# A change to a kernel

A Trainium2 kernel in Tile for eight cores. Each change is traced through the code before it is run; then its result is given, and at the end why.

## The inputs

From the reference program:

~~~python
kernel_name = 'mk_flamingo_gated_d1_seqx_r4_4d35fd'
~~~

The reference program's inputs, by name, type and shape, before any split over the cores:

~~~text
x: bfloat16 [16, 128, 512]
ctx_2048: bfloat16 [16, 128, 512]
g_xattn: bfloat16 [1]
g_ffn: bfloat16 [1]
L0_ffn_w_router: bfloat16 [512, 16]
L0_ffn_w_gate: bfloat16 [16, 512, 256]
L0_ffn_w_up: bfloat16 [16, 512, 256]
L0_ffn_w_down: bfloat16 [16, 256, 512]
L0_ffn_w_sh_gate: bfloat16 [512, 1408]
L0_ffn_w_sh_up: bfloat16 [512, 1408]
L0_ffn_w_sh_down: bfloat16 [1408, 512]
L0_ffn_w_sh_expert_gate: bfloat16 [512, 1]
~~~

## The kernel

This version passes the check below.

~~~python
import concourse.bass as bass
import concourse.tile as tile
from concourse import mybir
from concourse.libnrt import PhysicalAddress, get_dma_mask_from_physical, logical_to_physical_core_id
from concourse.masks import make_identity
BF = mybir.dt.bfloat16
F32 = mybir.dt.float32
I32 = mybir.dt.int32
ALU = mybir.AluOpType
ACT = mybir.ActivationFunctionType
GROUP = [list(range(8))]
NB, P, M = 2, 128, 512
E, F, SF = 16, 256, 1408
KT = 4
NSF = SF // 128
EPS = 1e-5
HM = 256
C = 96
NT = E * C // 128
ORDER = [4 * q + k for q in range(E // 4) for k in (3, 0, 1, 2)]
SAFE = 72.0
T = NB * P
MAGIC = 0x5F3759DF - (2 << 23)
def input_shard_spec():
    ax = ("core_a", "core_b", "hbm")
    return {"x": (ax, None, None), "ctx_2048": (ax, None, None)}
def kernel(tc, ins, outs):
    nc = tc.nc
    out = outs[0]
    mult, add, sub = ALU.mult, ALU.add, ALU.subtract
    with (
        tc.sbuf_pool(name="wts", bufs=1) as wp,
        tc.sbuf_pool(name="cst", bufs=1) as cp,
        tc.sbuf_pool(name="work", bufs=2) as kp,
        tc.psum_pool(name="ps", bufs=1) as pp,
        tc.manual_schedule(engines={mybir.EngineType.PE}),
    ):
        cnt = [0]
        def flat(ap):
            return ap.rearrange("p o m -> p (o m)")
        def bank(i, shape, dt=F32):
            cnt[0] += 1
            return pp.tile(shape, dt, name=f"bk{cnt[0]}", offset=2048 * i)
        xa = cp.tile([P, NB, M], BF, name="xa")
        x_sb = [xa[:, b] for b in range(NB)]
        c_sb = [cp.tile([P, M], BF, name=f"c{b}") for b in range(NB)]
        gates = cp.tile([P, 2], BF, name="gates")
        wr = cp.tile([P, KT, 17], BF, name="wr")
        for b in range(NB):
            nc.sync.dma_start(out=x_sb[b], in_=ins["x"][b])
            nc.scalar.dma_start(out=c_sb[b][:], in_=ins["ctx_2048"][b])
        nc.sync.dma_start(out=gates[:, 0:1], in_=ins["g_xattn"].rearrange("(o k) -> o k", o=1).broadcast_to([P, 1]))
        nc.sync.dma_start(out=gates[:, 1:2], in_=ins["g_ffn"].rearrange("(o k) -> o k", o=1).broadcast_to([P, 1]))
        nc.sync.dma_start(out=wr[:, :, 0:16], in_=ins["L0_ffn_w_router"].rearrange("(k p) e -> p k e", p=P))
        nc.sync.dma_start(out=wr[:, :, 16:17], in_=ins["L0_ffn_w_sh_expert_gate"].rearrange("(k p) e -> p k e", p=P),
                          allow_slow_non_contiguous=True)
        wsgu = wp.tile([P, 2, KT, SF], BF, name="wsgu", tag="wsgu")
        wsd = wp.tile([P, NSF, M], BF, name="wsd", tag="wsd")
        nc.sync.dma_start(out=wsgu[:, 0], in_=ins["L0_ffn_w_sh_gate"].rearrange("(k p) f -> p k f", p=P))
        nc.sync.dma_start(out=wsgu[:, 1], in_=ins["L0_ffn_w_sh_up"].rearrange("(k p) f -> p k f", p=P))
        nc.sync.dma_start(out=wsd[:], in_=ins["L0_ffn_w_sh_down"].rearrange("(k p) f -> p k f", p=P))
        wg = wp.tile([P, E, KT, F], BF, name="wg")
        wu = wp.tile([P, E, KT, F], BF, name="wu")
        wd = wp.tile([P, E, 2, M], BF, name="wd")
        for e in ORDER:
            nc.sync.dma_start(out=wg[:, e], in_=ins["L0_ffn_w_gate"][e].rearrange("(k p) f -> p k f", p=P))
            nc.sync.dma_start(out=wu[:, e], in_=ins["L0_ffn_w_up"][e].rearrange("(k p) f -> p k f", p=P))
            nc.sync.dma_start(out=wd[:, e], in_=ins["L0_ffn_w_down"][e].rearrange("(k p) f -> p k f", p=P))
        warm = cp.tile([P, 1], F32, name="warm")
        nc.vector.memset(warm[:], 0.0)
        nc.scalar.activation(warm[:], warm[:], ACT.Tanh)
        pidx = cp.tile([P, 1], I32, name="pidx")
        nc.gpsimd.iota(pidx[:], [[0, 1]], base=0, channel_multiplier=1)
        pbit = cp.tile([P, 1], I32, name="pbit")
        nc.vector.tensor_scalar(pbit[:], pidx[:], 16, None, op0=ALU.bitwise_and)
        masks = cp.tile([P, 2], F32, name="masks")
        mask = [masks[:, p:p + 1] for p in range(2)]
        nc.vector.tensor_scalar(mask[1], pbit[:], 1.0 / 16, None, op0=mult)
        lead = [nc.vector.tensor_scalar(mask[0], pbit[:], -1.0 / 16, 1.0, op0=mult, op1=add)]
        nhalf = cp.tile([P, 1], F32, name="nhalf")
        nc.gpsimd.memset(nhalf[:], -0.5)
        onea = cp.tile([P, 2, 32], BF, name="onea")
        ones = [onea[:, p] for p in range(2)]
        vta = cp.tile([P, 2, NB, KT, 4, 32], BF, name="vta")
        vt = [[vta[:, p, b] for p in range(2)] for b in range(NB)]
        ident = cp.tile([P, P], BF, name="ident")
        make_identity(nc, ident[:])
        for p in range(2):
            nc.gpsimd.memset(ones[p], 0.0)
            nc.gpsimd.memset(ones[p][:, 16 * p:16 * p + 16], 1.0)
        for p in range(2):
            nc.gpsimd.memset(vt[0][p], 0.0)
        tg = cp.tile([P, 2], F32, name="tg")
        tgh = cp.tile([P, 1], F32, name="tgh")
        pows = []
        def rsqrt(var, tag):
            ve = kp.tile([P, 1], F32, name="ve" + tag)
            nc.vector.tensor_scalar(ve[:], var, EPS, None, op0=add)
            rs = kp.tile([P, 1], F32, name="rs" + tag)
            pows.append(nc.gpsimd.tensor_tensor(rs[:], ve[:], nhalf[:], op=ALU.pow))
            return rs
        qa = cp.tile([P, NB, M], BF, name="qa")
        q = [qa[:, b] for b in range(NB)]
        kma = cp.tile([P, 2, NB, M], BF, name="kma")
        km = [[kma[:, p, b] for p in range(2)] for b in range(NB)]
        kone = [None]
        def behind(inst, other):
            tc.add_manual_dep(inst.ins, other.ins.name,
                              mybir.DependencyInfo(mybir.DependencyClass.NoSync, mybir.DependencyReason.DATA),
                              reason="order of the queue")
        def prep(b):
            st = kp.tile([P, 6], F32, name="sta")
            first = nc.vector.bn_stats(st[:], x_sb[b])
            behind(first, lead[0])
            mv = kp.tile([P, 2], F32, name="mva")
            nc.vector.bn_aggr(mv[:], st[:])
            rs = rsqrt(mv[:, 1:2], "a")
            k0 = nc.vector.tensor_scalar(km[b][0], c_sb[b][:], mask[0], None, op0=mult)
            lead[0] = nc.vector.tensor_scalar(q[b], x_sb[b], mv[:, 0:1], rs[:], op0=sub, op1=mult)
            behind(k0, first if b == 0 else lead[0])
            k1 = nc.vector.tensor_scalar(km[b][1], c_sb[b][:], mask[1], None, op0=mult)
            behind(k1, lead[0])
            kone[0] = k1
        def vprep(b):
            tp = bank(7, [P, KT, 4, 32], BF)
            for n in range(KT):
                nc.tensor.transpose(tp[:, n].rearrange("p a b -> p (a b)"), c_sb[b][:, n * P:(n + 1) * P], ident[:])
            for p in range(2):
                lead[0] = nc.vector.tensor_copy(vt[b][p][:, :, :, 16 * p:16 * p + 16], tp[:, :, :, 16 * p:16 * p + 16])
                behind(lead[0], kone[0])
        x1a = cp.tile([P, NB, M], F32, name="x1a")
        x1 = [x1a[:, b] for b in range(NB)]
        xna = cp.tile([P, NB, M], BF, name="xna")
        xn = [xna[:, b] for b in range(NB)]
        xnT = cp.tile([P, KT, T], BF, name="xnT")
        sta = cp.tile([P, NB, 2, 6], F32, name="sta2")
        ok = cp.tile([1, 1], I32, name="ok")
        okf = cp.tile([1, 1], F32, name="okf")
        hblk = cp.tile([P, 8], BF, name="hblk")
        bq = cp.tile([P, NB, 2], F32, name="bq")
        def bounds(b):
            for j, t in enumerate((q[b], c_sb[b][:])):
                behind(nc.vector.tensor_reduce(bq[:, b, j:j + 1], t, axis=mybir.AxisListType.X, op=ALU.max,
                                               apply_absolute_value=True), kone[0])
        def decide(bk):
            pr = kp.tile([P, NB], BF, name="bpr")
            nc.vector.scalar_tensor_tensor(pr[:], bq[:, :, 0], 0.25, bq[:, :, 1], op0=mult, op1=mult)
            ps = bank(bk, [1, NB, 8])
            for b in range(NB):
                nc.tensor.matmul(ps[:, b], lhsT=pr[:, b:b + 1], rhs=hblk[:], start=True, stop=True)
            mx = kp.tile([1, 1], F32, name="bmx")
            nc.vector.tensor_reduce(mx[:], ps[:].rearrange("p a b -> p (a b)"), axis=mybir.AxisListType.X, op=ALU.max)
            nc.vector.tensor_scalar(okf[:], mx[:], SAFE, None, op0=ALU.is_le)
            nc.vector.tensor_copy(ok[:], okf[:])
        pairs = [(b, h, p, n) for b in range(NB) for h in range(2) for p in range(2) for n in range(2)]
        sbank = [0]
        exps = []
        def emit_s(pr):
            b, h, p, npair = pr
            res = []
            for gp in range(2):
                ps = bank(2 * (sbank[0] % 3), [P, 2, M])
                sbank[0] += 1
                for n2 in range(2):
                    n = 2 * npair + n2
                    for j in range(2):
                        g = 2 * gp + j
                        nc.tensor.matmul(ps[:, j, n2 * HM:(n2 + 1) * HM],
                                         lhsT=km[b][p][32 * g:32 * g + 32, n * P:(n + 1) * P],
                                         rhs=q[b][32 * g:32 * g + 32, h * HM:(h + 1) * HM], start=True, stop=True)
                pt = kp.tile([P, 2, M], BF, name="pt", tag="pt", bufs=4)[:]
                exps.append(nc.scalar.activation(pt, ps[:], ACT.Exp, scale=0.25))
                res.append(pt)
            return res
        ab = {}
        def emit_pv(pr, pts):
            b, h, p, npair = pr
            if p == 0 and npair == 0:
                ab[0] = bank(6, [P, 2, HM])
            for k in (1, 0):
                for n2 in range(2):
                    n = 2 * npair + n2
                    for g in range(4):
                        w = vt[b][p][:, n, g, :] if k == 0 else ones[p]
                        nc.tensor.matmul(ab[0][32 * g:32 * g + 32, k, :], lhsT=w,
                                         rhs=pts[g // 2][:, g % 2, n2 * HM:(n2 + 1) * HM],
                                         start=(k == 1 and p == 0 and n == 0), stop=(p == 1 and n == KT - 1),
                                         tile_position=(0, 32 * g), skip_group_check=True)
        def post_half(b, h):
            cols = slice(h * HM, (h + 1) * HM)
            post_core([ab[0][:, k] for k in range(2)], x_sb[b][:, cols], x1[b][:, cols], sta[:, b, h], b == NB - 1 and h == 1)
        def post_core(acc, xc, x1c, stc, last):
            if last:
                o, sm = acc
            else:
                sb = kp.tile([P, 2, HM], F32, name="sb", bufs=1)
                nc.vector.tensor_copy(sb[:], ab[0][:])
                o, sm = sb[:, 0], sb[:, 1]
            tt = kp.tile([P, HM], F32, name="tt", tag="tt", bufs=1)
            nc.vector.transpose(tt[:], sm)
            rc = kp.tile([P, 8, 2], F32, name="rc")
            nc.vector.reciprocal(rc[:], tt[:].rearrange("p (b s r) -> p b s r", b=8, s=2)[:, :, :, 0])
            r2 = kp.tile([P, 8, 2, 16], F32, name="r2", tag="r2", bufs=1)
            nc.vector.tensor_scalar(r2[:], rc[:].unsqueeze(3).broadcast_to([P, 8, 2, 16]), tg[:, 0:1], None, op0=mult)
            rr = kp.tile([P, HM], F32, name="rr", tag="tt", bufs=1)
            nc.vector.transpose(rr[:], r2[:].rearrange("p b s r -> p (b s r)"))
            on = kp.tile([P, HM], F32, name="on", tag="r2", bufs=1)
            nc.vector.tensor_tensor(on[:], o, rr[:], op=mult)
            nc.vector.tensor_tensor(x1c, on[:], xc, op=add)
            nc.vector.bn_stats(stc, x1c)
        done = {}
        def post_norm(b):
            done[b] = norm_core(sta[:, b], x1[b], xn[b])
        def norm_core(st, x1b, xnb):
            mv = kp.tile([P, 2], F32, name="mvf")
            aggr = nc.vector.bn_aggr(mv[:], st)
            rs = rsqrt(mv[:, 1:2], "f")
            return aggr, nc.vector.tensor_scalar(xnb, x1b, mv[:, 0:1], rs[:], op0=sub, op1=mult)
        def post_tr(b, bk):
            tr_core([xn[b][:, k * P:(k + 1) * P] for k in range(KT)], xnT[:, :, b * P:(b + 1) * P], bk)
        def tr_core(xk, xt, bk):
            tp = bank(bk, [P, KT, P], BF)
            for k in range(KT):
                nc.tensor.transpose(tp[:, k], xk[k], ident[:])
            nc.vector.tensor_copy(xt, tp[:])
        comba = cp.tile([P, NB, E], BF, name="comba")
        comb = [comba[:, b] for b in range(NB)]
        msk = [cp.tile([P, E], BF, name=f"msk{b}") for b in range(NB)]
        pma = cp.tile([P, NB, E], BF, name="pma")
        pms = [pma[:, b] for b in range(NB)]
        good = cp.tile([1, 1], I32, name="good")
        G = [cp.tile([P, NT, P], BF, name=f"G{b}") for b in range(NB)]
        Gw = [cp.tile([P, NT, P], BF, name=f"Gw{b}") for b in range(NB)]
        GT = cp.tile([P, NB, NT, P], BF, name="GT")
        def parts(t):
            t4 = t[:].rearrange("p (q k) c -> p q k c", q=4)
            return t4[:, :, :, 0:C], t4[:, :, :, C:P]
        def spread(v):
            v4 = v.rearrange("p (q k) -> p q k", q=4)
            return (v4[:, :, 0:3].unsqueeze(3).broadcast_to([P, 4, 3, C]),
                    v4[:, :, 3:4].unsqueeze(3).broadcast_to([P, 4, 3, 32]))
        def slots(b, e):
            q, k = divmod(e, 4)
            return G[b][:, 3 * q + k, 0:C] if k < 3 else G[b][:, 3 * q:3 * q + 3, C:P]
        gatea = cp.tile([P, NB], F32, name="gatea")
        gate = [gatea[:, b:b + 1] for b in range(NB)]
        def router(b, bk):
            return route_core([xnT[:, k, b * P:(b + 1) * P] for k in range(KT)], msk[b][:], comb[b], gate[b], bk)
        def route_core(xt, mskb, combb, gateb, bk):
            lg = bank(bk, [P, 17])
            for k in range(KT):
                nc.tensor.matmul(lg[:], lhsT=xt[k], rhs=wr[:, k, :], start=k == 0, stop=k == KT - 1)
            ls = kp.tile([P, 17], F32, name="ls")
            nc.vector.tensor_copy(ls[:], lg[:])
            m8 = kp.tile([P, 8], F32, name="m8")
            nc.vector.max(m8[:], ls[:, 0:16])
            nc.vector.tensor_scalar(mskb, ls[:, 0:16], m8[:, 3:4], None, op0=ALU.is_ge)
            nm = kp.tile([P, 1], F32, name="nm")
            nc.vector.tensor_scalar(nm[:], m8[:, 0:1], -1.0, None, op0=mult)
            ex = kp.tile([P, 16], F32, name="ex")
            nc.scalar.activation(ex[:], ls[:, 0:16], ACT.Exp, bias=nm[:])
            th = kp.tile([P, 1], F32, name="th")
            nc.scalar.activation(th[:], ls[:, 16:17], ACT.Tanh, scale=0.5)
            def weights():
                em = kp.tile([P, 16], F32, name="em")
                es = kp.tile([P, 1], F32, name="es")
                nc.vector.scalar_tensor_tensor(em[:], ls[:, 0:16], m8[:, 3:4], ex[:], op0=ALU.is_ge, op1=mult, accum_out=es[:])
                er = kp.tile([P, 1], F32, name="er")
                nc.vector.reciprocal(er[:], es[:])
                nc.vector.tensor_scalar(combb, em[:], er[:], tgh[:], op0=mult, op1=mult)
                g1 = kp.tile([P, 1], F32, name="g1")
                nc.vector.tensor_scalar(g1[:], th[:], 1.0, 0.5, op0=add, op1=mult)
                nc.vector.tensor_scalar(gateb, g1[:], tgh[:], None, op0=mult)
            return weights
        def positions(b, bk):
            ps2 = bank(bk, [P, 2 * E])
            ps = ps2[:, 0:E]
            nc.tensor.matmul(ps, lhsT=ustr[:], rhs=msk[b][:], start=True, stop=b == 0)
            if b == 1:
                nc.tensor.matmul(ps, lhsT=uall[:], rhs=msk[0][:], start=False, stop=True)
                for b2 in range(NB):
                    nc.tensor.matmul(ps2[0:1, E:2 * E], lhsT=uall[:, 0:1], rhs=msk[b2][:], start=b2 == 0, stop=b2 == 1)
            pm = pms[b]
            nc.vector.scalar_tensor_tensor(pm, msk[b][:], -128.0, ps, op0=mult, op1=add)
            if b == 1:
                cm = kp.tile([1, 1], F32, name="cm")
                nc.vector.tensor_reduce(cm[:], ps2[0:1, E:2 * E], axis=mybir.AxisListType.X, op=ALU.max)
                nc.vector.tensor_scalar(good[:], cm[:], float(C), okf[:], op0=ALU.is_le, op1=mult)
            at = (iot[:].unsqueeze(1).unsqueeze(1).broadcast_to([P, 4, 3, C]),
                  iot[:].rearrange("p (k c) -> p k c", k=3).unsqueeze(1).broadcast_to([P, 4, 3, 32]))
            def onehot(q, n):
                r = slice(q, q + n)
                return [nc.vector.tensor_tensor(o[:, r], v[:, r], i[:, r], op=ALU.is_equal)
                        for o, v, i in zip(parts(G[b]), spread(pm), at)]
            return onehot
        def weigh(b, q, n):
            r = slice(q, q + n)
            return [nc.gpsimd.tensor_tensor(o[:, r], g[:, r], v[:, r], op=mult)
                    for o, g, v in zip(parts(Gw[b]), parts(G[b]), spread(comb[b]))]
        def gtrans(b, hf, bk):
            n = NT // 2
            tp = bank(bk, [P, n, P], BF)
            for t in range(n):
                nc.tensor.transpose(tp[:, t], Gw[b][:, n * hf + t, :], ident[:])
            nc.any.tensor_copy(GT[:, b, n * hf:n * hf + n, :], tp[:])
        def gather(n):
            e = ORDER[n]
            ps = bank(4 + n % 2, [P, KT, C])
            for k in range(KT):
                for b in range(NB):
                    o = ps[:, k] if e % 4 < 3 else ps[:, k].rearrange("p (a c) -> p a c", a=3)
                    nc.tensor.matmul(o, lhsT=xn[b][:, k * P:(k + 1) * P], rhs=slots(b, e), start=b == 0, stop=b == 1)
            xg = kp.tile([P, KT, C], BF, name="xg", bufs=3)
            nc.vector.tensor_copy(xg[:], ps[:])
            return xg
        def glu(act, gps, ups, shape, tag, idle=False):
            th = kp.tile(shape, BF, name="th" + tag, tag="th" + tag)
            tanh = nc.scalar.activation(th[:], gps, ACT.Tanh, scale=0.5)
            sg = kp.tile(shape, BF, name="sg" + tag, tag="sg" + tag)
            if idle == "pool":
                behind(tanh, exps[-1])
                nc.scalar.activation(th[:], th[:], ACT.Copy, bias=1.0)
                nc.gpsimd.tensor_tensor(sg[:], th[:], gps, op=mult)
                nc.gpsimd.tensor_tensor(act, sg[:], ups, op=mult)
                return
            stt = nc.vector.scalar_tensor_tensor(sg[:], th[:], 1.0, gps, op0=add, op1=mult)
            if idle:
                behind(stt, done[1][0])
                us = kp.tile(shape, BF, name="us" + tag, tag="us" + tag)
                nc.scalar.copy(us[:], ups)
                nc.gpsimd.tensor_tensor(act, sg[:], us[:], op=mult)
            else:
                nc.vector.tensor_tensor(act, sg[:], ups, op=mult)
        sacts = {}
        def sh_gu(i0, nf, b, bk, idle=False):
            gu = bank(bk, [P, 2, nf, P])
            for w in range(2):
                for f in range(nf):
                    i = i0 + f
                    for k in range(KT):
                        nc.tensor.matmul(gu[:, w, f], lhsT=wsgu[:, w, k, i * P:(i + 1) * P],
                                         rhs=xnT[:, k, b * P:(b + 1) * P], start=k == 0, stop=k == KT - 1)
            if idle == "raw":
                rw = kp.tile([P, 2, nf, P], BF, name="rw", tag="rw", bufs=3)
                copies.append(nc.vector.tensor_copy(rw[:], gu[:]))
                return lambda: sh_act(i0, nf, b, rw, "pool")
            sh_act(i0, nf, b, gu, idle)
        def sh_act(i0, nf, b, gu, idle=False):
            a = kp.tile([P, nf, P], BF, name=f"ash{nf}", tag=f"ash{nf}", bufs=(1, 7)[nf - 1])
            glu(a[:], gu[:, 0], gu[:, 1], [P, nf, P], f"s{nf}", idle)
            for f in range(nf):
                sacts[i0 + f, b] = a[:, f]
        def sh_down(i0, nf, b, acc):
            for i in range(i0, i0 + nf):
                nc.tensor.matmul(acc[:], lhsT=sacts[i, b], rhs=wsd[:, i, :], start=i == 0, stop=i == NSF - 1)
        def sh_add(b, acc):
            nc.vector.scalar_tensor_tensor(x1[b], acc[:], gate[b], x1[b], op0=mult, op1=add)
        ustr = cp.tile([P, P], BF, name="ustr")
        uall = cp.tile([P, P], BF, name="uall")
        iot = cp.tile([P, C], BF, name="iot")
        prep(0)
        pend = None
        wts0 = [None]
        raws, copies, hot0 = [], [], []
        def mid(i):
            if i == 1:
                prep(1)
                for p in range(2):
                    nc.gpsimd.memset(vt[1][p], 0.0)
                nc.gpsimd.memset(ustr[:], 1.0)
                nc.gpsimd.affine_select(out=ustr[:], in_=ustr[:], pattern=[[1, P]], compare_op=ALU.is_gt,
                                        fill=0.0, base=0, channel_multiplier=-1)
                nc.gpsimd.memset(uall[:], 1.0)
                nc.gpsimd.memset(hblk[:], 1.0)
                nc.gpsimd.affine_select(out=hblk[:], in_=hblk[:], pattern=[[-16, 8]], compare_op=ALU.is_ge,
                                        fill=0.0, base=0, channel_multiplier=1)
                nc.gpsimd.affine_select(out=hblk[:], in_=hblk[:], pattern=[[16, 8]], compare_op=ALU.is_ge,
                                        fill=0.0, base=15, channel_multiplier=-1)
                nc.gpsimd.iota(iot[:], [[1, C]], base=-128, channel_multiplier=0, allow_small_or_imprecise_dtypes=True)
                behind(nc.scalar.activation(tg[:], gates[:], ACT.Tanh), exps[0])
                behind(nc.vector.tensor_scalar(tgh[:], tg[:, 1:2], 0.5, None, op0=mult), kone[0])
            elif i == 2:
                bounds(0)
                bounds(1)
                vprep(1)
            elif i == 3:
                decide(7)
            elif i == 8:
                post_norm(0)
            elif i == 11:
                post_tr(0, 7)
            elif i == 12:
                wts0[0] = router(0, 7)
            elif i == 13:
                wts0[0]()
                hot0.append(positions(0, 7))
                raws.append(sh_gu(0, 2, 0, 2 * (sbank[0] % 3), "raw"))
                sbank[0] += 1
            elif i == 14:
                raws.append(sh_gu(2, 2, 0, 7, "raw"))
            elif i == 15:
                raws.append(sh_gu(4, 2, 0, 7, "raw"))
        for i, pr in enumerate(pairs):
            pts = emit_s(pr)
            if i == 0:
                vprep(0)
            else:
                emit_pv(*pend)
                if pend[0][2:] == (1, 1):
                    post_half(pend[0][0], pend[0][1])
            mid(i)
            pend = (pr, pts)
        emit_pv(*pend)
        post_half(1, 1)
        post_norm(1)
        sacc = [None, None]
        sacc[0] = bank(0, [P, M])
        for j in range(4):
            for hot in hot0[0](j, 1):
                behind(hot, copies[1])
        for f in raws:
            f()
        sh_gu(6, 2, 0, 2, True)
        sh_gu(8, 2, 0, 3, True)
        sh_down(0, 4, 0, sacc[0])
        sh_gu(10, 1, 0, 4, True)
        post_tr(1, 7)
        sh_down(4, 2, 0, sacc[0])
        wts1 = router(1, 6)
        sh_down(6, 2, 0, sacc[0])
        sh_gu(0, 2, 1, 2, True)
        wts1()
        sh_gu(2, 2, 1, 3, True)
        positions(1, 7)(0, 4)
        for j in range(4):
            for w in weigh(0, j, 1):
                behind(w, pows[-1])
        weigh(1, 0, 4)
        sh_down(8, 3, 0, sacc[0])
        sh_add(0, sacc[0])
        sacc[1] = bank(1, [P, M])
        sh_gu(4, 2, 1, 6)
        sh_gu(6, 2, 1, 2)
        sh_down(0, 2, 1, sacc[1])
        sh_gu(8, 2, 1, 3)
        sh_down(2, 4, 1, sacc[1])
        goodr = nc.values_load(good[:], min_val=0, max_val=1,
                              skip_runtime_bounds_check_because="a comparison result is 0 or 1")
        xgs = {0: gather(0)}
        sh_gu(10, 1, 1, 3)
        sh_down(6, 2, 1, sacc[1])
        xgs[1] = gather(1)
        def ex_gu(n, xg):
            e = ORDER[n]
            gu = bank(2 + n % 2, [P, 2, 2, C])
            for w, W in ((0, wg), (1, wu)):
                for f in range(2):
                    for k in range(KT):
                        nc.tensor.matmul(gu[:, w, f], lhsT=W[:, e, k, f * P:(f + 1) * P], rhs=xg[:, k, :],
                                         start=k == 0, stop=k == KT - 1)
            a = kp.tile([P, 2, C], BF, name="aex", bufs=3)
            glu(a[:], gu[:, 0], gu[:, 1], [P, 2, C], "e")
            return a
        def ex_down(n, a):
            e = ORDER[n]
            ps = bank(6 + n % 2, [C, M])
            for f in range(2):
                nc.tensor.matmul(ps[:], lhsT=a[:, f, :], rhs=wd[:, e, f, :], start=f == 0, stop=f == 1)
            q, k = divmod(e, 4)
            if k < 3:
                nc.scalar.copy(ytile(3 * q + k)[0:C], ps[:])
            else:
                for j in range(3):
                    nc.scalar.copy(ytile(3 * q + j)[C:P], ps[32 * j:32 * j + 32])
        def ytile(t):
            if t // 2 not in ys:
                ys[t // 2] = kp.tile([P, 2, M], BF, name="y", tag="pt" if t < 8 else "y", bufs=4 if t < 8 else 2)
            return ys[t // 2][:, t % 2]
        def rebuild():
            srow = [kp.tile([P, 1], F32, name=f"srow{p}", bufs=1) for p in range(2)]
            lowb = kp.tile([P, 1], I32, name="lowb", bufs=1)
            nc.vector.tensor_scalar(lowb[:], pidx[:], 15, None, op0=ALU.bitwise_and)
            for p in range(2):
                nc.vector.tensor_scalar(srow[p][:], lowb[:], 1.5, mask[1 - p], op0=ALU.is_le, op1=mult)
            zero = Gw[1][:, 0]
            qp = Gw[1][:, 4:12].rearrange("p (s k) c -> p s (k c)", s=2)
            pts = [G[j][:].rearrange("p e c -> p (e c)")[:, 0:2 * M].rearrange("p (a m) -> p a m", a=2) for j in range(2)]
            kb = Gw[0][:, 0:8].rearrange("p (s k) c -> p s (k c)", s=2)
            qst = Gw[0][:, 8:12].rearrange("p a c -> p (a c)")
            kst, qm = Gw[1][:, 1], Gw[1][:, 3]
            vst = Gw[1][:, 2:3].rearrange("p a (g c) -> p a g c", g=4)
            ost = kp.tile([P, 32], BF, name="ost", bufs=1)
            nc.vector.memset(zero, 0.0)
            nc.gpsimd.memset(GT[:], 0.0)
            nc.gpsimd.memset(pma[:], 0.0)
            for t in range(0, NT, 2):
                ytile(t)
                nc.gpsimd.memset(ys[t // 2][:], 0.0)
            nc.tensor.matmul(accs[0][:], lhsT=zero, rhs=x_sb[0][:, 0:HM], start=True, stop=True)
            with tc.For_i(0, NB) as b:
                ob = bass.ds(b, 1)
                nc.gpsimd.tensor_copy(kb, kma[:, :, ob, :].rearrange("p s o m -> p s (o m)"))
                with tc.For_i(0, KT) as mt:
                    cm = bass.ds(mt * P, P)
                    nc.gpsimd.tensor_copy(qm, flat(qa[:, ob, cm]))
                    for p in range(2):
                        nm = kp.tile([P, 4, 2, 16], BF, name="nmx", bufs=1)
                        nc.vector.memset(nm[:], 0.0)
                        for gp in range(2):
                            ps = bank(2 + 2 * gp, [P, 2, M])
                            for j in range(2):
                                r = slice(64 * gp + 32 * j, 64 * gp + 32 * j + 32)
                                nc.tensor.matmul(ps[:, j], lhsT=qm[r], rhs=kb[r, p], start=True, stop=True)
                            mx = kp.tile([P, 2], F32, name="tmx")
                            nc.vector.tensor_reduce(mx[:], ps[:], axis=mybir.AxisListType.X, op=ALU.max)
                            hi, lo = (nm[:, 2 * gp:2 * gp + 2, 1 - p, c] for c in range(2))
                            nc.vector.tensor_scalar(hi, mx[:], -1.0, None, op0=mult)
                            nc.vector.scalar_tensor_tensor(lo, mx[:], -1.0, hi, op0=mult, op1=sub)
                        tp = bank(6, [P, P], BF)
                        nc.tensor.transpose(tp[:], nm[:].rearrange("p a b c -> p (a b c)"), ident[:])
                        nc.vector.scalar_tensor_tensor(qp[:, p, cm], qm, mask[p], tp[:], op0=mult, op1=add)
                for p in range(2):
                    nc.vector.tensor_scalar(flat(kma[:, p, ob, :]), flat(kma[:, p, ob, :]), srow[p][:], None, op0=add)
                av = [bank(6 + k, [P, M]) for k in range(2)]
                for k in range(2):
                    nc.tensor.matmul(av[k][:], lhsT=zero, rhs=x_sb[0], start=True, stop=True)
                with tc.For_i(0, 2) as p:
                    op = bass.ds(p, 1)
                    nc.gpsimd.tensor_copy(qst, flat(qp[:, op, :]))
                    nc.gpsimd.tensor_copy(ost[:], flat(onea[:, op, :]))
                    with tc.For_i(0, KT) as n:
                        nc.gpsimd.tensor_copy(kst, kma[:, op, ob, bass.ds(n * P, P)].rearrange("p a b m -> p (a b m)"))
                        nc.gpsimd.tensor_copy(vst, vta[:, op, ob, bass.ds(n, 1)].rearrange("p a b n g c -> p (a b n) g c"))
                        for gp in range(2):
                            ps = bank(2 + 2 * gp, [P, 2, M])
                            for j in range(2):
                                r = slice(64 * gp + 32 * j, 64 * gp + 32 * j + 32)
                                nc.tensor.matmul(ps[:, j], lhsT=kst[r], rhs=qst[r], start=True, stop=True)
                            nc.scalar.activation(pts[gp], ps[:], ACT.Exp, scale=0.25)
                        for k in range(2):
                            for g in range(4):
                                nc.tensor.matmul(av[k][32 * g:32 * g + 32], lhsT=ost[:] if k else vst[:, 0, g, :], rhs=pts[g // 2][:, g % 2],
                                                 start=False, stop=True, tile_position=(0, 32 * g), skip_group_check=True)
                for h in range(2):
                    ch = slice(h * HM, (h + 1) * HM)
                    post_core([av[0][:, ch], av[1][:, ch]], flat(xa[:, ob, ch]), flat(x1a[:, ob, ch]),
                              flat(sta[:, ob, h]), True)
                x1b = flat(x1a[:, ob, :])
                norm_core(sta[:, ob].rearrange("p o a b -> p (o a) b"), x1b, flat(xna[:, ob, :]))
                xt = [xnT[:, k, bass.ds(b * P, P)] for k in range(KT)]
                tr_core([flat(xna[:, ob, k * P:(k + 1) * P]) for k in range(KT)], xnT[:, :, bass.ds(b * P, P)], 6)
                route_core(xt, msk[0][:], flat(comba[:, ob, :]), gatea[:, ob], 7)()
                acc = bank(1, [P, M])
                nc.tensor.matmul(acc[:], lhsT=zero, rhs=x_sb[0], start=True, stop=True)
                with tc.For_i(0, NSF) as i:
                    gu = bank(2, [P, 2, P])
                    for w in range(2):
                        for k in range(KT):
                            nc.tensor.matmul(gu[:, w], lhsT=wsgu[:, w, k, bass.ds(i * P, P)], rhs=xt[k], start=k == 0, stop=k == KT - 1)
                    a = kp.tile([P, 1, P], BF, name="ash1", tag="ash1", bufs=1)
                    glu(a[:, 0], gu[:, 0], gu[:, 1], [P, P], "s1")
                    nc.tensor.matmul(acc[:], lhsT=a[:, 0], rhs=flat(wsd[:, bass.ds(i, 1), :]), start=False, stop=True,
                                     skip_group_check=True)
                nc.vector.scalar_tensor_tensor(x1b, acc[:], gatea[:, ob], x1b, op0=mult, op1=add)
        def spill():
            cr = [kp.tile([P, E], F32, name=f"cr{b}", bufs=1) for b in range(NB)]
            for b in range(NB):
                nc.vector.scalar_tensor_tensor(cr[b][:], pms[b], float(C - 128), comb[b], op0=ALU.is_ge, op1=mult)
            with tc.For_i(0, E) as e:
                one = bass.ds(e, 1)
                a = []
                for f in range(2):
                    gu = bank(2 + f, [P, 2, T])
                    for w, W in ((0, wg), (1, wu)):
                        for k in range(KT):
                            nc.tensor.matmul(gu[:, w], lhsT=W[:, one, k, f * P:(f + 1) * P].rearrange("p o f -> p (o f)"),
                                             rhs=xnT[:, k, :], start=k == 0, stop=k == KT - 1)
                    a.append(kp.tile([P, 2, P], BF, name="ash2", tag="ash2", bufs=7)[:].rearrange("p a b -> p (a b)"))
                    glu(a[f], gu[:, 0], gu[:, 1], [P, T], "s2")
                for b in range(NB):
                    ps = bank(4 + b, [P, M])
                    for f in range(2):
                        nc.tensor.matmul(ps[:], lhsT=a[f][:, b * P:(b + 1) * P],
                                         rhs=wd[:, one, f, :].rearrange("p o f -> p (o f)"), start=f == 0, stop=f == 1)
                    nc.vector.scalar_tensor_tensor(x1[b], ps[:], cr[b][:, one], x1[b], op0=mult, op1=add)
        NP = 4
        accs = {}
        def combine(i, t0, t1):
            b, h = i // 2, i % 2
            if i not in accs:
                accs[i] = bank(i, [P, HM])
            for t in range(t0, t1):
                nc.tensor.matmul(accs[i][:], lhsT=GT[:, b, t, :], rhs=ytile(t)[:, h * HM:(h + 1) * HM], start=t == 0, stop=t >= t1 - 1,
                                 skip_group_check=True)
        acts, ys = {}, {}
        acts[0] = ex_gu(0, xgs[0])
        sh_down(8, 3, 1, sacc[1])
        sh_add(1, sacc[1])
        for n, e in enumerate(ORDER):
            if n + 2 < E:
                xgs[n + 2] = gather(n + 2)
            if n + 1 < E:
                acts[n + 1] = ex_gu(n + 1, xgs[n + 1])
            else:
                combine(0, 0, NT - 1)
            if 1 <= n <= 4:
                gtrans((n - 1) // 2, (n - 1) % 2, (n - 1) % 2)
            ex_down(n, acts[n])
        with tc.If(goodr == 0, preferred_fallthrough_block=False):
            okr = nc.values_load(ok[:], min_val=0, max_val=1,
                                 skip_runtime_bounds_check_because="a comparison result is 0 or 1")
            with tc.If(okr == 0):
                rebuild()
            spill()
        every = wp.tile([P, NP, 8, HM], BF, name="every", tag="wsgu")
        mine = wp.tile([P, NP, HM], BF, name="mine", tag="wsd")
        for i in range(NP):
            b, h = i // 2, i % 2
            combine(i, NT - 1 if i == 0 else 0, NT)
            nc.vector.tensor_tensor(mine[:, i], accs[i][:], x1[b][:, h * HM:(h + 1) * HM], op=add)
        ov = out.rearrange("(r b) p (h f) -> b h p r f", b=NB, h=2)
        with tc.collective(replica_groups=GROUP, shared_outs=[every[:]], sems=NP) as cc:
            for arm in tc.SwitchCoreId([mybir.EngineType.Pool, mybir.EngineType.SP]):
                me = arm.logical % 8
                base = arm.logical - me
                phys = [logical_to_physical_core_id(base + r, arm.node_id_4) for r in range(8)]
                if me == 0:
                    total = sum(bin(get_dma_mask_from_physical(phys[r], phys[0])).count("1") for r in range(1, 8))
                    cc.wait_entry_barrier(synchronizes=[])
                    for i in range(NP):
                        nc.sync.dma_start(out=ov[i // 2, i % 2, :, 0, :], in_=mine[:, i])
                        cc.wait_inc(cc.sems[i], total, acquire=[every[:, i]])
                        nc.sync.dma_start(out=ov[i // 2, i % 2, :, 1:8, :], in_=every[:, i, 1:8])
                else:
                    pa = PhysicalAddress.from_phys(phys[0], node_id=arm.node_id_4)
                    for i in range(NP):
                        cc.remote_dma(every[:, i, me], mine[:, i], remote_sem=cc.sems[i], pid=pa.pnc, routing_id=pa.rid,
                                      dma_engine_mask=get_dma_mask_from_physical(phys[me], phys[0]))
~~~

## The check

Each version is built for the chip and then run in the instruction-level simulator with its race detector on. The run must end, and the outputs must be finite and agree with the reference within bounds. A version can fail by a data race, a semaphore race, a deadlock, NaN or inf, wrong values, a read of memory that it has not written, or a refusal by the build. The simulator fills memory that was never written with NaN and refuses most reads of bytes that still belong to an earlier tile. Tile gives a tile its slot at its first write; tiles of one tag take their slots in the order in which the code first writes them, while other ready work may be reordered; a deadlock over slots is found when the kernel is built. The race detector takes semaphore waits and drains, with what follows from them, as order. Queue order serves between TensorE's matmuls and transposes, except in the row-tile case below; on another engine it does not order a compute instruction's write after an earlier compute instruction's read, whatever the distance. It also counts as data races, when nothing orders them, two engines on one PSUM bank and 32-partition quadrant, reads included; two matmuls from different row tiles of one tiling mode into one bank and quadrant; and two Pool instructions in which different Q7 cores both read or both write the same 16 partitions, the cores being counted from each operand's start partition. A wait on an engine's compute instruction covers its earlier compute instructions. Most reads of SBUF or PSUM bytes last written under another tensor's name are refused, padding included.

## Change 1, to the kernel above

~~~diff
--- before.py
+++ after.py
@@ -463,15 +463,23 @@
             return a
         def ex_down(n, a):
             e = ORDER[n]
+            q, k = divmod(e, 4)
+            if n == E - 1:
+                for h in range(2):
+                    cols = slice(h * HM, (h + 1) * HM)
+                    ps = bank(6 + h, [C, HM])
+                    for f in range(2):
+                        nc.tensor.matmul(ps[:], lhsT=a[:, f, :], rhs=wd[:, e, f, cols], start=f == 0, stop=f == 1)
+                    nc.scalar.copy(ytile(3 * q + k)[0:C, cols], ps[:])
+                return
             ps = bank(6 + n % 2, [C, M])
             for f in range(2):
                 nc.tensor.matmul(ps[:], lhsT=a[:, f, :], rhs=wd[:, e, f, :], start=f == 0, stop=f == 1)
-            q, k = divmod(e, 4)
             if k < 3:
                 nc.scalar.copy(ytile(3 * q + k)[0:C], ps[:])
             else:
                 for j in range(3):
-                    nc.scalar.copy(ytile(3 * q + j)[C:P], ps[32 * j:32 * j + 32])
+                    (nc.scalar.copy if j else nc.vector.tensor_copy)(ytile(3 * q + j)[C:P], ps[32 * j:32 * j + 32])
         def ytile(t):
             if t // 2 not in ys:
                 ys[t // 2] = kp.tile([P, 2, M], BF, name="y", tag="pt" if t < 8 else "y", bufs=4 if t < 8 else 2)
@@ -496,7 +504,8 @@
             for t in range(0, NT, 2):
                 ytile(t)
                 nc.gpsimd.memset(ys[t // 2][:], 0.0)
-            nc.tensor.matmul(accs[0][:], lhsT=zero, rhs=x_sb[0][:, 0:HM], start=True, stop=True)
+            for acc in accs.values():
+                nc.tensor.matmul(acc[:], lhsT=zero, rhs=x_sb[0][:, 0:HM], start=True, stop=True)
             with tc.For_i(0, NB) as b:
                 ob = bass.ds(b, 1)
                 nc.gpsimd.tensor_copy(kb, kma[:, :, ob, :].rearrange("p s o m -> p s (o m)"))
@@ -583,10 +592,11 @@
                         nc.tensor.matmul(ps[:], lhsT=a[f][:, b * P:(b + 1) * P],
                                          rhs=wd[:, one, f, :].rearrange("p o f -> p (o f)"), start=f == 0, stop=f == 1)
                     nc.vector.scalar_tensor_tensor(x1[b], ps[:], cr[b][:, one], x1[b], op0=mult, op1=add)
-        NP = 4
-        accs = {}
+        PIECES = [(b, h) for h in range(2) for b in range(NB)]
+        NP = len(PIECES)
+        accs, done_to = {}, {}
         def combine(i, t0, t1):
-            b, h = i // 2, i % 2
+            b, h = PIECES[i]
             if i not in accs:
                 accs[i] = bank(i, [P, HM])
             for t in range(t0, t1):
@@ -603,9 +613,12 @@
                 acts[n + 1] = ex_gu(n + 1, xgs[n + 1])
             else:
                 combine(0, 0, NT - 1)
+                done_to[0] = NT - 1
             if 1 <= n <= 4:
                 gtrans((n - 1) // 2, (n - 1) % 2, (n - 1) % 2)
             ex_down(n, acts[n])
+        combine(1, 0, 6)
+        done_to[1] = 6
         with tc.If(goodr == 0, preferred_fallthrough_block=False):
             okr = nc.values_load(ok[:], min_val=0, max_val=1,
                                  skip_runtime_bounds_check_because="a comparison result is 0 or 1")
@@ -615,8 +628,8 @@
         every = wp.tile([P, NP, 8, HM], BF, name="every", tag="wsgu")
         mine = wp.tile([P, NP, HM], BF, name="mine", tag="wsd")
         for i in range(NP):
-            b, h = i // 2, i % 2
-            combine(i, NT - 1 if i == 0 else 0, NT)
+            b, h = PIECES[i]
+            combine(i, done_to.get(i, 0), NT)
             nc.vector.tensor_tensor(mine[:, i], accs[i][:], x1[b][:, h * HM:(h + 1) * HM], op=add)
         ov = out.rearrange("(r b) p (h f) -> b h p r f", b=NB, h=2)
         with tc.collective(replica_groups=GROUP, shared_outs=[every[:]], sems=NP) as cc:
@@ -628,9 +641,9 @@
                     total = sum(bin(get_dma_mask_from_physical(phys[r], phys[0])).count("1") for r in range(1, 8))
                     cc.wait_entry_barrier(synchronizes=[])
                     for i in range(NP):
-                        nc.sync.dma_start(out=ov[i // 2, i % 2, :, 0, :], in_=mine[:, i])
+                        nc.sync.dma_start(out=ov[PIECES[i]][:, 0, :], in_=mine[:, i])
                         cc.wait_inc(cc.sems[i], total, acquire=[every[:, i]])
-                        nc.sync.dma_start(out=ov[i // 2, i % 2, :, 1:8, :], in_=every[:, i, 1:8])
+                        nc.sync.dma_start(out=ov[PIECES[i]][:, 1:8, :], in_=every[:, i, 1:8])
                 else:
                     pa = PhysicalAddress.from_phys(phys[0], node_id=arm.node_id_4)
                     for i in range(NP):
~~~

### Trace

1. The hunks in order.
- `ex_down`: the last trip (n = 15) is split into two [96, 256] fp32 halves in banks 6 and 7. For k == 3, the j = 0 copy moves from ScalarE to VectorE.
- `rebuild`: the zeroing matmul now covers every entry of `accs`, not only `accs[0]`.
- `PIECES` replaces i // 2, i % 2, and `done_to` appears beside `accs`.
- Tail of the expert loop: `done_to[0] = 11`, then `combine(1, 0, 6)` in bank 1, before the `tc.If`.
- Final loop: `combine(i, done_to.get(i, 0), NT)`.
- Output DMAs: `ov[PIECES[i]][:, 0, :]` and `[:, 1:8, :]`.

2. Last trip of `ex_down`. ORDER takes q = 3 last with k in the order 3, 0, 1, 2, so n = 15 has e = 14, q = 3, k = 2. Tile 3*3 + 2 = 11 is `ys[5][:, 1]`. The early return skips the k == 3 branch, which this trip never takes. Each half is 256 * 4 = 1024 bytes, within one bank. Bank 6 was last used by n = 14 and bank 7 by n = 13; both are drained by `nc.scalar.copy`, and Tile tracks those reads before the new writes. The halves write columns 0–255 and 256–511 of rows 0–95. Rows 96–127 of tile 11 came from e = 15 at n = 12 (j = 2). All of tile 11 is therefore written before any combine reads t = 11.

3. The VectorE copy. Could `nc.vector.tensor_copy(ytile(3 * q)[C:P], ps[0:32])` collide in PSUM with the ScalarE copies of `ps[32:64]` and `ps[64:96]`? All three are in one bank, but in quadrants 0, 1 and 2. The Trainium skill's PSUM page states that different quadrants of one bank run clean together, so there is no conflict. The input is one fp32 PSUM tensor and the output is bf16 SBUF on partitions 96–127. That is a legal operand pair, with the same partition shift that ScalarE used for j = 0.

4. Slot order of `y`. For q = 0, VectorE first writes `ys[0]` and ScalarE first writes `ys[1]` at j = 2. `ys[0..3]` take the four "pt" slots, whose attention tiles were finished by `emit_pv` long before. `ys[4]` and `ys[5]` take the two "y" slots. None of these tiles waits on another `ys` tile's release, so the engine change makes no cycle.

5. Pieces and output. PIECES = [(0,0), (1,0), (0,1), (1,1)], NP = 4. `combine`, the `mine` add and the output all use this same list, and the senders and core 0 index `every` and `sems` by the same i. `ov` has dims b, h, p, r, f; indexing it by the tuple leaves [p, r, f], so `[:, 0, :]` and `[:, 1:8, :]` have the earlier shapes. The semaphore totals do not change.

6. `combine(1, 0, 6)` itself. It takes b = 1, h = 0, in `accs[1] = bank(1, [P, HM])`. Reads: `GT[:, 1, 0:6, :]`, written by `gtrans(1, 0, 0)` at n = 3, and tiles 0–5, written by q = 0 and q = 1 (n = 0 to 7). Earlier users of bank 1 are `sacc[1]`, read by `sh_add(1, ...)` before the loop, and `gtrans` at n = 2 and n = 4, whose copies have been traced. So the bank is free at its first write. Matmul t = 0 has start=True, and t = 6 to 11 after the If have start=False; the partial sum in bank 1 has to survive from before the If to after it.

7. Does anything inside the If take bank 1? `spill` uses `bank(2 + f, [P, 2, T])`, 2*256*4 = 2048 bytes, so banks 2 and 3, then `bank(4 + b, ...)`, banks 4 and 5. None is bank 1.

8. `rebuild` bank by bank. The scores use `bank(2 + 2 * gp, [P, 2, M])`, 4096 bytes, so banks 2–3 and 4–5. `tp` uses bank 6; `av` banks 6 and 7; `tr_core(..., 6)` bank 6; `route_core(..., 7)` bank 7; `gu = bank(2, ...)` bank 2. Before the NSF loop stands `acc = bank(1, [P, M])`, 2048 bytes: all of bank 1. No hunk touches that line.

9. In the version before, only `accs[0]` in bank 0 was live across the If; `accs[1]` was first written afterwards, so bank 1 was free for `acc`. Now `accs[1]` is live. Its first write is the t = 0 matmul before the If; its last accesses are `combine(1, 6, 12)` and the `mine[:, 1]` add after it. Does the new zeroing loop `for acc in accs.values()` close this? It writes `accs[1]` under its own name at the head of `rebuild`, which handles the stale partial sum, but does not release the bytes. It is one more access within the same lifetime.

10. Following the slot: `acc` is a new tile at offset 2048, overlapping `accs[1]`, and gets its place at its first write, `nc.tensor.matmul(acc[:], lhsT=zero, ...)`. That place becomes free only on the release of `accs[1]`, which depends on all its accessors, including those after the If. PE is under `tc.manual_schedule`, and an If block is scheduled as one unit, so `combine(1, 6, 12)` cannot move ahead of the block. `acc` waits for `accs[1]`; the last users of `accs[1]` wait for the block that holds `acc`. That is a cycle over a slot, and does not need the branch to be taken at run time, because both branches are traced.

11. Bank 0 for comparison: `accs[0]` is live across the If, and nothing in `rebuild` or `spill` calls `bank(0, ...)`. Bank 0 shows no cycle. Its sum resumes at `done_to[0]` = 11 with t = 11, as before.

12. Weighing. The copies, the split and the reordered pieces hold. The conflict in bank 1 is certain from the printed lines and arises at build time. If an explicit offset did not make `acc` wait, `combine(1, 6, ...)` would accumulate on bytes last written under `acc`'s name whenever `rebuild` ran, which would be a refused read or wrong sums. The slot rule makes the build's deadlock the first failure. Forecast: the build finds `acc` in bank 1 waiting for the release of `accs[1]`, and reports a deadlock.

Verdict before the run: it deadlocks (chance of passing: 6 in 100).

### Result

The version deadlocked.

~~~text
concourse.bass_interp.DeadlockException: Deadlock detected!
Tile bk127_2126 (needed by I-1950, BassTileLoopBlock from kernel.py::509) is waiting for a slot of tag 'offset=2048 bytes=2048 bufs=1 align_bytes=32' of pool 'ps' (bufs=1); all of that tag's slots are held by bk114_1916.
If the tiles on a line above must be live at the same time, raise bufs= for their tag or give some of them another tag.
If tiles on the same bytes must be live at the same time, give one of them other bytes, for example with offset= or a larger ring window.
Core 0, ins I-5245, BassTileRelease from test.py::544 deadlocked waiting for instruction I-2014, InstTensorScalarPtr from kernel.py::532 to complete in instruction I-5245
Core 0, ins I-5246, BassTileRelease from test.py::544 deadlocked waiting for instruction I-2015, InstTensorScalarPtr from kernel.py::532 to complete in instruction I-5246
Core 0 deadlocked waiting for tile slot bk127_2126 (space=PSUM, bytes=262144, tag=Some("offset=2048 bytes=2048 bufs=1 align_bytes=32_ps_104")) in instruction I-1950
~~~

## Trying a fix

Step 10 found it. bk127_2126 is `acc` of `rebuild`; offset=2048 is bank 1, held by bk114_1916, `accs[1]`. I-1950 at kernel.py::509 is the `b` loop; 532, its `srow` add, waits inside. `acc` needs another bank; bank 4 is idle there.

~~~diff
--- before.py
+++ after.py
@@ -560,5 +560,5 @@
                 tr_core([flat(xna[:, ob, k * P:(k + 1) * P]) for k in range(KT)], xnT[:, :, bass.ds(b * P, P)], 6)
                 route_core(xt, msk[0][:], flat(comba[:, ob, :]), gatea[:, ob], 7)()
-                acc = bank(1, [P, M])
+                acc = bank(4, [P, M])
                 nc.tensor.matmul(acc[:], lhsT=zero, rhs=x_sb[0], start=True, stop=True)
                 with tc.For_i(0, NSF) as i:
~~~

With `acc` in bank 4, nothing inside the If claims banks 0 or 1, so neither live sum blocks the loop. The score tiles in banks 4 and 5 are read before `acc` begins, `gu` stays in bank 2, and `spill` takes bank 4 only afterwards. The tile fills one bank as before. What remains is a fault hidden behind the build, in the split last trip or the VectorE copy; steps 2 to 6 speak against one. Chance of passing: 90 in 100.

The patched version passed the check.

The run confirms that moving `acc` to bank 4 removes the slot cycle and that no second fault hid behind it in the check; the patched version was not run on a chip. The patch cures the fault for the check. `combine(1, 0, 6)`, the split last trip and the reordered pieces all stay, and no order is added. By the code, bank 3 or 5 would serve as well, though no run tried either.

## Why change 1 failed

The check states the first half of the deciding rule: a tile takes its slot at its first write. The message shows the second half at work: a tile at an explicit offset waits while another tile holds the slot. The holder is released only after all its accessors, here including those after the If. Before the change, `accs[1]` was first written after the If, so bank 1 was free inside it.

On a chip. The build stops while the instructions are being ordered, so no program exists and nothing reaches a chip.

The trace in hindsight. The forecast was right. Steps 9 and 10 decided it, and they hold. Step 6's list of the earlier users of bank 1 leaves out the attention scores, whose tiles at offset 0 span banks 0 and 1 and are read before `sacc[1]` is written. The result settles the doubt left in step 12, whether an explicit offset makes a tile wait for its slot: the message shows that it does. The patched version keeps the split last trip, the VectorE copy and the reordered pieces, and passes with them. Step 10's account of the If as one unit rests on a stated Tile rule, not on a printed line.

To carry over. When a change starts an accumulation before a conditional block and finishes it after, list every tile that the block places on any of the same PSUM bytes, whatever its start offset, including in branches rarely taken at run time. Zeroing the held tile inside the block does not free its slot.
